# A change to a kernel

A Trainium2 kernel in Tile for eight cores. Each change is traced through the code before it is run; then its result is given, and at the end why.

## The inputs

From the reference program:

~~~python
kernel_name = 'mk_recurrent_d1_jaxref_r4_ee35cf'
_drawn_inputs = setup_float32
def setup_float32(seed: int=0):
    np.random.seed(seed)
    _w = jnp.asarray
    def _L0_attn_setup():
        import jax, jax.numpy as jnp
        import numpy as np
        N_HEADS = 16
        ROPE_BASE = 10000.0
        def _rope(x):
            B, L, H, Dh = x.shape
            half = Dh // 2
            inv_freq = 1.0 / ROPE_BASE ** (jnp.arange(0, half, dtype=jnp.float32) / half)
            ang = jnp.arange(L, dtype=jnp.float32)[:, None] * inv_freq[None, :]
            cos = jnp.concatenate([jnp.cos(ang), jnp.cos(ang)], axis=-1).astype(x.dtype)
            sin = jnp.concatenate([jnp.sin(ang), jnp.sin(ang)], axis=-1).astype(x.dtype)
            cos = cos[None, :, None, :]
            sin = sin[None, :, None, :]
            x1, x2 = (x[..., :half], x[..., half:])
            rot = jnp.concatenate([-x2, x1], axis=-1)
            return x * cos + rot * sin
        key = jax.random.key(0)
        k1, k2, k3 = jax.random.split(key, 3)
        B, L, D = (2, 512, 256)
        x = jax.random.normal(k1, (B, L, D), dtype=jnp.float32)
        w_qkv = jax.random.normal(k2, (3 * D, D), dtype=jnp.float32) * D ** (-0.5)
        w_out = jax.random.normal(k3, (D, D), dtype=jnp.float32) * D ** (-0.5)
        return {'x': x, 'w_qkv': w_qkv, 'w_out': w_out}
    _L0_attn_in = _L0_attn_setup()
    def _L0_ffn_setup():
        import jax, jax.numpy as jnp
        import numpy as np
        B, S, H, E, D = (4, 1024, 256, 8, 64)
        key = jax.random.key(0)
        k0, k1, k2, k3, k4 = jax.random.split(key, 5)
        scale_h = 1.0 / np.sqrt(H)
        scale_d = 1.0 / np.sqrt(D)
        return {'x': jax.random.normal(k0, (B, S, H), dtype=jnp.float32), 'gate_w': jax.random.normal(k1, (E, H), dtype=jnp.float32) * scale_h, 'wg': jax.random.normal(k2, (E, H, D), dtype=jnp.float32) * scale_h, 'wu': jax.random.normal(k3, (E, H, D), dtype=jnp.float32) * scale_h, 'wd': jax.random.normal(k4, (E, D, H), dtype=jnp.float32) * scale_d}
    _L0_ffn_in = _L0_ffn_setup()
    _d = {'L0_attn_x': _L0_attn_in['x'], 'L0_attn_w_qkv': _L0_attn_in['w_qkv'], 'L0_attn_w_out': _L0_attn_in['w_out'], 'L0_ffn_gate_w': _L0_ffn_in['gate_w'], 'L0_ffn_wg': _L0_ffn_in['wg'], 'L0_ffn_wu': _L0_ffn_in['wu'], 'L0_ffn_wd': _L0_ffn_in['wd']}
    _x0 = _d['L0_attn_x']
    _d['L0_attn_x'] = jax.random.normal(jax.random.fold_in(jax.random.key(0), 1), (2, 2048, 256), dtype=_x0.dtype)
    del _x0
    return _d
def setup_float32(seed=0):
    import zlib
    import numpy as np
    out = dict(_drawn_inputs(seed))
    spreads = {}
    factors = {}
    for name, (base, spread) in spreads.items():
        noise = np.random.default_rng([zlib.crc32(name.encode()), seed]).standard_normal(out[name].shape)
        drawn = base * np.exp(spread * noise) if base else spread * noise
        out[name] = jnp.asarray(drawn.astype(out[name].dtype))
    for name, factor in factors.items():
        out[name] = (out[name] * factor).astype(out[name].dtype)
    return out
def setup_inputs():
    return {k: jnp.asarray(v).astype(jnp.bfloat16) for k, v in setup_float32(0).items()}
~~~

## The kernel

This version passes the check below.

~~~python
import numpy as np
import ml_dtypes
import concourse.bass as bass
import concourse.tile as tile
from concourse import mybir
F32 = mybir.dt.float32
BF16 = mybir.dt.bfloat16
ALU = mybir.AluOpType
AF = mybir.ActivationFunctionType
AX = mybir.AxisListType
B, L, D = 2, 2048, 256
H, DH = 16, 16
E, FD = 8, 64
EPS = 1e-5
NCH = 4
RING = 3
RSUM_MIN, RSUM_MAX = 1e-36, 1e25
RUNS = [(0, 0, 512), (1, 0, 512), (2, 0, 256), (3, 0, 256), (2, 256, 256), (3, 256, 128), (3, 384, 64), (3, 448, 64)]
def input_shard_spec():
    return {"L0_attn_x": ("core_a", None, None)}
def _tables():
    half = DH // 2
    inv = (1.0 / np.float32(10000.0) ** (np.arange(half, dtype=np.float32) / half)).astype(np.float32)
    ang = np.arange(L, dtype=np.float32)[:, None] * inv[None, :]
    cos, sin = np.cos(ang), np.sin(ang)
    pos = np.arange(L).reshape(NCH, 128, 4).transpose(0, 2, 1).reshape(-1)
    c8, s8 = cos[pos].T, sin[pos].T
    c16, s16 = np.concatenate([c8, c8]), np.concatenate([s8, s8])
    tk = np.tile(np.concatenate([c16, s16]), (4, 1)).reshape(128, NCH, 512)
    cq = 0.25 * np.tile(np.concatenate([c16, c16]), (4, 1)).reshape(128, NCH, 512)
    sq = 0.25 * np.tile(np.concatenate([s16, s16]), (4, 1)).reshape(128, NCH, 512)
    tk = np.concatenate([tk, tk[:, :3]], axis=1)
    bf = ml_dtypes.bfloat16
    return tk.astype(bf), np.stack([cq, sq], axis=2).astype(bf)
def _expanders():
    keep = np.zeros((16, 16), np.float32)
    rot = np.zeros((16, 16), np.float32)
    for d in range(16):
        keep[d, d] = 1
    for d in range(8):
        rot[d + 8, d] = -1
        rot[d, d + 8] = 1
    out = np.zeros((4, 128, 128), np.float32)
    out[3] = np.eye(128)
    for h in range(4):
        for half in (0, 64):
            r, c = slice(half + h * 16, half + h * 16 + 16), h * 32
            for m, (a, b) in enumerate(((keep, keep), (rot, rot), (keep, rot))):
                out[m, r, c : c + 16] = a
                out[m, r, c + 16 : c + 32] = b
    return np.ascontiguousarray(out.transpose(1, 0, 2)).astype(ml_dtypes.bfloat16)
def _den_rows():
    sel = np.zeros((128, 260), np.float32)
    sel[:, 0:128] = np.eye(128)
    for m in range(128):
        sel[32 * (m // 32) + 16, 128 + m] = 1
    for h in range(4):
        sel[32 * h + 16, 256 + h] = 1
    return sel
def kernel(tc, ins, outs):
    nc = tc.nc
    x = ins["L0_attn_x"]
    wqkv, wout = ins["L0_attn_w_qkv"], ins["L0_attn_w_out"]
    gate, wg, wu, wd = (ins["L0_ffn_" + n] for n in ("gate_w", "wg", "wu", "wd"))
    out = outs[0]
    tk_np, cs_np = _tables()
    tk_d = nc.inline_tensor(tk_np, name="rope_k")
    cs_d = nc.inline_tensor(cs_np, name="rope_q")
    ex_d = nc.inline_tensor(_expanders(), name="expanders")
    sd_d = nc.inline_tensor(_den_rows(), name="den_rows")
    io_d = nc.inline_tensor(np.tile(np.arange(E, dtype=np.float32), (128, 4, 1)), name="iota_e")
    from contextlib import ExitStack
    with ExitStack() as es:
        const = es.enter_context(tc.sbuf_pool(name="const", bufs=1))
        work = es.enter_context(tc.sbuf_pool(name="work", bufs=2))
        pp = es.enter_context(tc.sbuf_pool(name="pp", bufs=6))
        ps_s = es.enter_context(tc.psum_pool(name="ps_s", bufs=RING))
        ps_o = es.enter_context(tc.psum_pool(name="ps_o", bufs=1))
        ps_m = es.enter_context(tc.psum_pool(name="ps_m", bufs=7 - 2 * RING))
        def misc(shape, dtype=F32):
            return ps_m.tile(shape, dtype, tag="m", name="m")
        pid = nc.sync.partition_id()
        xr = [const.tile([128, 4, 256], BF16, name=f"x{c}") for c in range(NCH)]
        w_sb = const.tile([128, 6, 256], BF16, name="w_sb")
        ex_sb = const.tile([128, 4, 128], BF16, name="ex_sb")
        ident = ex_sb[:, 3]
        tk = const.tile([128, NCH, 512], BF16, name="tk")
        cs = const.tile([128, 2, 512], BF16, name="cs")
        def load_x(c, ts=slice(0, 4)):
            off = nc.sync.snap(((pid + c) & 3) * 512)
            nc.sync.dma_start(
                out=xr[c][:, ts, :], in_=x[0, bass.ds(off, 512), :].rearrange("(p t) d -> p t d", t=4)[:, ts, :]
            )
        nc.scalar.dma_start(out=w_sb[:], in_=wqkv[:, :].rearrange("(b p) d -> p b d", p=128))
        load_x(0, slice(0, 2))
        load_x(0, slice(2, 4))
        nc.sync.dma_start(out=ex_sb[:], in_=ex_d[:, :, :])
        load_x(1)
        r = nc.sync.snap(pid & 3)
        nc.sync.dma_start(out=cs[:], in_=cs_d[:, bass.ds(r, 1), :, :].rearrange("p o a n -> p (o a) n"))
        nc.sync.dma_start(out=tk[:], in_=tk_d[:, bass.ds(r, NCH), :])
        for c in range(2, NCH):
            load_x(c)
        wout_sb = const.tile([128, 2, 256], BF16, name="wout_sb")
        nc.sync.dma_start(out=wout_sb[:], in_=wout[:, :].rearrange("(b p) d -> p b d", p=128))
        gate_sb = const.tile([E, 256], BF16, name="gate_sb")
        nc.sync.dma_start(out=gate_sb[:], in_=gate[:, :])
        iota = const.tile([128, 4, E], F32, name="iota")
        nc.sync.dma_start(out=iota[:], in_=io_d[:, :, :])
        selden = const.tile([128, 260], F32, name="selden")
        nc.sync.dma_start(out=selden[:], in_=sd_d[:, :])
        wg_sb = const.tile([128, 2, E, FD], BF16, name="wg_sb")
        wu_sb = const.tile([128, 2, E, FD], BF16, name="wu_sb")
        for kk in range(2):
            for src, dst in ((wg, wg_sb), (wu, wu_sb)):
                nc.sync.dma_start(
                    out=dst[:, kk], in_=src[:, kk * 128 : (kk + 1) * 128, :].rearrange("e p d -> p e d")
                )
        wd_sb = const.tile([128, 4, 256], BF16, name="wd_sb")
        nc.sync.dma_start(
            out=wd_sb[:], in_=wd[:, :, :].rearrange("e d h -> (e d) h").rearrange("(b p) h -> p b h", p=128)
        )
        mhalf = const.tile([128, 4], F32, name="mhalf")
        ones = const.tile([128, 512], BF16, name="ones")
        wx = [const.tile([128, 3, 2, 128], BF16, name=f"wx{g}") for g in range(4)]
        wvT = const.tile([128, 2, 256], BF16, name="wvT")
        woT = const.tile([128, 2, 256], BF16, name="woT")
        gwT = const.tile([128, 2, E], BF16, name="gwT")
        def expand_mm(g, ps, ms=range(3)):
            rows = slice(64 * (g % 2), 64 * (g % 2) + 64)
            for i, m in enumerate(ms):
                for kk in range(2):
                    nc.tensor.matmul(
                        ps[:, i, kk, :],
                        w_sb[rows, g // 2 + (2 if m == 2 else 0), kk * 128 : (kk + 1) * 128],
                        ex_sb[rows, m, :],
                        start=True,
                        stop=True,
                    )
        def expand(g):
            ps = ps_s.tile([128, 2, 512], F32, name="s")
            pv = ps[:].rearrange("p a (m k n) -> p (a m) k n", m=2, k=2)
            expand_mm(g, pv)
            return lambda: act_copy(wx[g][:], pv[:, 0:3])
        def expand_part(g, ms):
            ps = misc([128, len(ms), 2, 128])
            expand_mm(g, ps, ms)
            dve_copy(wx[g][:, ms.start : ms.stop], ps[:])
        def flip_mm(src, extra=0):
            bank = misc([128, 512])
            warm(extra, bank[:])
            ps = bank[:, 0:256].bitcast(BF16).rearrange("p (k n) -> p k n", k=2)
            for kk in range(2):
                for b in range(2):
                    nc.tensor.transpose(
                        ps[:, kk, b * 128 : (b + 1) * 128], src[:, b, kk * 128 : (kk + 1) * 128], ident
                    )
            return ps
        act_copy = lambda o, i: nc.scalar.copy(out=o, in_=i)
        dve_copy = lambda o, i: nc.vector.tensor_copy(out=o, in_=i)
        xnT = [const.tile([128, 2, 512], BF16, name=f"xnT{c}") for c in range(NCH)]
        va_all = const.tile([128, 16, H, 32], BF16, name="va")
        va = [va_all[:, 4 * c : 4 * c + 4] for c in range(NCH)]
        kT_all = const.tile([128, 4, NCH * 512], BF16, name="kT")
        kT = [[kT_all[:, g, c * 512 : c * 512 + 512] for c in range(NCH)] for g in range(4)]
        qT_all = const.tile([128, 4 * 512], BF16, name="qT")
        qT = [qT_all[:, g * 512 : g * 512 + 512] for g in range(4)]
        nmean0 = const.tile([128, 4], F32, name="nmean0")
        sts, mvs, rstds, xns = {}, {}, {}, {}
        def stats(c, ts=range(4)):
            if c not in sts:
                sts[c] = work.tile([128, 4, 6], F32, name="st")
            for t in ts:
                nc.vector.bn_stats(out=sts[c][:, t, :], in_=xr[c][:, t, :])
        def moments(c):
            st = sts.pop(c)
            mv = work.tile([128, 4, 2], F32, name="mv")
            for t in range(4):
                nc.vector.bn_aggr(out=mv[:, t, :], in_=st[:, t, :])
            nmean = work.tile([128, 4], F32, name="nmean")
            nc.vector.tensor_scalar(nmean[:], mv[:, :, 0], -1.0, None, ALU.mult)
            ve = work.tile([128, 4], F32, name="ve")
            rstd = work.tile([128, 4], F32, name="rstd")
            nc.gpsimd.tensor_scalar(ve[:], mv[:, :, 1], 1.0, EPS, ALU.mult, ALU.add)
            nc.gpsimd.tensor_tensor(out=rstd[:], in0=ve[:], in1=mhalf[:], op=ALU.pow)
            nmr = work.tile([128, 4], F32, name="nmr")
            nc.gpsimd.tensor_tensor(out=nmr[:], in0=nmean[:], in1=rstd[:], op=ALU.mult)
            rstds[c] = rstd, nmr
        mv0 = const.tile([128, 4, 2], F32, name="mv0")
        epst = const.tile([128, 1], F32, name="epst")
        mv1 = const.tile([128, 4, 2], F32, name="mv1")
        def stats_moments(c, mv, ts):
            st = work.tile([128, 4, 6], F32, name="st")
            for i, t in enumerate(ts):
                nc.vector.bn_stats(out=st[:, t, :], in_=xr[c][:, t, :])
                if i:
                    nc.vector.bn_aggr(out=mv[:, t - 1, :], in_=st[:, t - 1, :])
            nc.vector.bn_aggr(out=mv[:, ts[-1], :], in_=st[:, ts[-1], :])
        def root(var):
            std = work.tile([128, 4], F32, name="std")
            n = var.shape[1]
            nc.scalar.activation(std[:, 0:n], var, AF.Sqrt, bias=epst[:])
            return std[:, 0:n]
        def one_over(std):
            rstd = work.tile([128, 4], F32, name="rstd")
            nc.vector.reciprocal(rstd[:, 0 : std.shape[1]], std)
            return rstd
        xns[0] = [const.tile([128, 256], BF16, name=f"xn0_{t}") for t in range(4)]
        xns[1] = [const.tile([128, 256], BF16, name=f"xn1_{t}") for t in range(4)]
        nmean1 = const.tile([128, 4], F32, name="nmean1")
        def centred(c, t, rstd, eng=None):
            (eng or nc.gpsimd).tensor_scalar(
                xns[c][t][:], xr[c][:, t, :], (nmean0, nmean1)[c][:, t : t + 1], rstd, ALU.add, ALU.mult
            )
        def normed(c, engines="PPPP"):
            rstd, nmr = rstds.pop(c)
            xns[c] = xn = [const.tile([128, 256], BF16, name=f"xn{c}_{t}") for t in range(4)]
            for t in range(4):
                if engines[t] == "A":
                    nc.scalar.activation(
                        xn[t][:], xr[c][:, t, :], AF.Identity, bias=nmr[:, t : t + 1], scale=rstd[:, t : t + 1]
                    )
                else:
                    (nc.vector if engines[t] == "D" else nc.gpsimd).tensor_scalar(
                        xn[t][:], xr[c][:, t, :], rstd[:, t : t + 1], nmr[:, t : t + 1], ALU.mult, ALU.add
                    )
        def turn_mm(ps, xn, ts):
            for t in ts:
                for kk in range(2):
                    nc.tensor.transpose(
                        ps[:, kk, t * 128 : (t + 1) * 128], xn[t][:, kk * 128 : (kk + 1) * 128], ident
                    )
        def turn(c):
            ps = misc([128, 2, 512], BF16)
            turn_mm(ps, xns.pop(c), range(4))
            dve_copy(xnT[c][:], ps[:])
        def turn_first(spare):
            xn = xns.pop(0)
            ps = [misc([128, 2, 512], BF16), spare[:, 0:512].bitcast(BF16).rearrange("p (k n) -> p k n", k=2)]
            for i in range(2):
                turn_mm(ps[i], xn, (2 * i, 2 * i + 1))
            for i in range(2):
                cols = slice(i * 256, i * 256 + 256)
                dve_copy(xnT[0][:, :, cols], ps[i][:, :, cols])
        def project(dst, g, m, c, cols=slice(0, 512)):
            for kk in range(2):
                nc.tensor.matmul(dst, wx[g][:, m, kk, :], xnT[c][:, kk, cols], start=kk == 0, stop=kk == 1)
        def keys(g, c):
            ps = misc([128, 512])
            project(ps[:], g, 2, c)
            nc.vector.tensor_tensor(out=kT[g][c], in0=ps[:], in1=tk[:, c, :], op=ALU.mult)
        qtmps = {}
        def query_half(g, i):
            if i == 0:
                qtmps[g] = work.tile([128, 2, 512], F32, name="qtmp")
            ps = misc([128, 512])
            project(ps[:], g, i, 0)
            nc.vector.tensor_tensor(out=qtmps[g][:, i], in0=ps[:], in1=cs[:, i, :], op=ALU.mult)
            if i == 1:
                tmp = qtmps.pop(g)
                nc.gpsimd.tensor_tensor(out=qT[g], in0=tmp[:, 0], in1=tmp[:, 1], op=ALU.add)
        def values_mm(ps, c, ts):
            for i, t in enumerate(ts):
                for kk in range(2):
                    nc.tensor.matmul(
                        ps[:, i, :],
                        xnT[c][:, kk, t * 128 : (t + 1) * 128],
                        wvT[:, kk, :],
                        start=kk == 0,
                        stop=kk == 1,
                    )
        def values_out(ps, c, t0, n):
            dve_copy(
                va[c][:, t0 : t0 + n, :, 0:16].rearrange("p t h d -> p (t h) d"),
                ps.rearrange("p t (h d) -> p (t h) d", d=16),
            )
        def values(c, t2):
            ps = misc([128, 2, 256])
            values_mm(ps, c, (2 * t2, 2 * t2 + 1))
            values_out(ps[:], c, 2 * t2, 2)
        xT = const.tile([128, 2, 512], BF16, name="xT")
        oneh = const.tile([128, 4, E], F32, name="oneh")
        gsil = const.tile([128, 4, 256], F32, name="gsil")
        def router0():
            bank = misc([128, 512])
            warm(1, bank[:])
            ps = bank[:, 0:E].bitcast(BF16).rearrange("p (k n) -> p k n", k=2)
            for kk in range(2):
                nc.tensor.transpose(ps[:, kk, :], gate_sb[:, kk * 128 : (kk + 1) * 128], ident[0:E, 0:E])
            dve_copy(gwT[:], ps)
        def router1():
            ps = misc([128, 2, 512], BF16)
            for t in range(4):
                for kk in range(2):
                    nc.tensor.transpose(
                        ps[:, kk, t * 128 : (t + 1) * 128], xr[0][:, t, kk * 128 : (kk + 1) * 128], ident
                    )
            dve_copy(xT[:], ps[:])
        def router2():
            ps = misc([128, 5, E])
            for kk in range(2):
                nc.tensor.matmul(ps[:, 4, :], ones[:, 0:128], gwT[:, kk, :], start=kk == 0, stop=kk == 1)
            for t in range(4):
                for kk in range(2):
                    nc.tensor.matmul(
                        ps[:, t, :],
                        xT[:, kk, t * 128 : (t + 1) * 128],
                        gwT[:, kk, :],
                        start=kk == 0,
                        stop=kk == 1,
                    )
            raw = work.tile([128, 5, E], F32, name="raw")
            dve_copy(raw[:], ps[:])
            lg = work.tile([128, 4, E], F32, name="lg")
            for t in range(4):
                nc.vector.scalar_tensor_tensor(
                    out=lg[:, t, :],
                    in0=raw[:, 4, :],
                    scalar=nmean0[:, t : t + 1],
                    in1=raw[:, t, :],
                    op0=ALU.mult,
                    op1=ALU.add,
                )
            mx = work.tile([128, 4], F32, name="mx")
            nc.vector.tensor_reduce(out=mx[:], in_=lg[:], axis=AX.X, op=ALU.max)
            eq = work.tile([128, 4, E], F32, name="eq")
            nc.vector.tensor_tensor(
                out=eq[:], in0=lg[:], in1=mx[:].unsqueeze(2).to_broadcast([128, 4, E]), op=ALU.is_equal
            )
            nc.vector.scalar_tensor_tensor(
                out=eq[:], in0=eq[:], scalar=-float(E), in1=iota[:], op0=ALU.mult, op1=ALU.add
            )
            nc.vector.tensor_reduce(out=mx[:], in_=eq[:], axis=AX.X, op=ALU.min)
            nc.vector.tensor_tensor(
                out=oneh[:], in0=eq[:], in1=mx[:].unsqueeze(2).to_broadcast([128, 4, E]), op=ALU.is_equal
            )
        rgs, its, itTs = {}, {}, {}
        def expert_in(t, w):
            ps = misc([128, E, FD])
            for kk in range(2):
                nc.tensor.matmul(ps[:], xnT[0][:, kk, t * 128 : (t + 1) * 128], w[:, kk], start=kk == 0, stop=kk == 1)
            return ps
        def expert0(t):
            pg = expert_in(t, wg_sb)
            rgs[t] = rg = work.tile([128, E, FD], BF16, name="rg")
            nc.vector.scalar_tensor_tensor(
                out=rg[:],
                in0=pg[:],
                scalar=0.0,
                in1=oneh[:, t, :].unsqueeze(2).to_broadcast([128, E, FD]),
                op0=ALU.max,
                op1=ALU.mult,
            )
        def expert1(t):
            pu = expert_in(t, wu_sb)
            rg = rgs.pop(t)
            ru = work.tile([128, E, FD], BF16, name="ru")
            nc.vector.tensor_tensor(out=ru[:], in0=rg[:], in1=pu[:], op=ALU.mult)
            its[t] = it = work.tile([128, E * FD], BF16, name="it")
            nc.gpsimd.tensor_tensor(
                out=it[:], in0=ru[:].rearrange("p e d -> p (e d)"), in1=rg[:].rearrange("p e d -> p (e d)"), op=ALU.mult
            )
        def expert2(t0):
            ps = misc([128, 2, 4, 128], BF16)
            for i in range(2):
                it = its.pop(t0 + i)
                for b in range(4):
                    nc.tensor.transpose(ps[:, i, b, :], it[:, b * 128 : (b + 1) * 128], ident)
            itTs[t0] = itT = work.tile([128, 2, 4, 128], BF16, name="itT")
            dve_copy(itT[:], ps[:])
        ymoe = const.tile([128, 4, 256], F32, name="ymoe")
        def expert3(t0):
            itT = itTs.pop(t0)
            py = misc([128, 2, 256])
            for i in range(2):
                for b in range(4):
                    nc.tensor.matmul(py[:, i, :], itT[:, i, b, :], wd_sb[:, b, :], start=b == 0, stop=b == 3)
            dve_copy(ymoe[:, t0 : t0 + 2, :], py[:])
        def silu():
            th = const.tile([128, 4, 256], F32, name="th")
            nc.scalar.activation(th[:], ymoe[:], AF.Tanh, scale=0.5)
            nc.vector.scalar_tensor_tensor(
                out=gsil[:], in0=th[:], scalar=1.0, in1=ymoe[:], op0=ALU.add, op1=ALU.mult
            )
        attT_all = const.tile([128, 2 * 512], BF16, name="attT")
        attT = [attT_all[:, m * 512 : m * 512 + 512] for m in range(2)]
        atts = const.tile([128, 2, 4, 2, 4, 16], BF16, name="atts")
        qab = const.tile([128, 2, 512], BF16, name="qab")
        def score_mm(s, g, q0, qw, banks, j, qs=None):
            qs = qs or [qT[g]]
            for n, q in enumerate(qs):
                for b, (kts, h) in enumerate(banks):
                    rows = slice(32 * h, 32 * h + 32)
                    c, t = divmod(kts[j], 4)
                    nc.tensor.matmul(
                        s[:, b, j * qw : (j + 1) * qw],
                        kT[g][c][rows, t * 128 : (t + 1) * 128],
                        q[rows, q0 : q0 + qw],
                        start=n == 0,
                        stop=n == len(qs) - 1,
                    )
        def exp_tile(s):
            p = pp.tile([128, 2, 512], BF16, name="p")
            nc.scalar.activation(p[:], s[:], AF.Exp)
            return p
        def mix_mm(o, p, g, q0, qw, banks, j):
            cols = slice(q0, q0 + qw) if g == 0 else slice(0, qw)
            for b, (kts, h) in enumerate(banks):
                c, t = divmod(kts[j], 4)
                nc.tensor.matmul(
                    o[32 * h : 32 * h + 32, cols],
                    va[c][:, t, 4 * g + h, :],
                    p[:, b, j * qw : (j + 1) * qw],
                    start=kts[j] == 0 and (g, q0) != (0, 256),
                    stop=kts[j] == 15,
                    tile_position=(0, 32 * h),
                )
        def mix_turned(o, p, g, qw, banks, j):
            for b, (kts, h) in enumerate(banks):
                c, t = divmod(kts[j], 4)
                p0 = 64 * (h // 2)
                nc.tensor.matmul(
                    o[p0 : p0 + 64, h % 2, :],
                    p[:, b, j * qw : (j + 1) * qw],
                    va[c][:, t, 4 * g + h, :],
                    start=(kts[j], h % 2) == (0, 0),
                    stop=(kts[j], h % 2) == (15, 1),
                    tile_position=(0, p0),
                )
        oTs = {}
        rsum = const.tile([128, 4, 4, 4], F32, name="rsum")
        safe = const.tile([128, 8], BF16, name="safe")
        def in_range_few(i, rd):
            rows, n = slice(0, rd.shape[0]), rd.shape[1]
            hi = work.tile([128, n], F32, name="hi")
            nc.vector.tensor_scalar(hi[rows], rd, RSUM_MAX, None, ALU.is_le)
            nc.vector.scalar_tensor_tensor(
                out=safe[rows, i : i + n], in0=rd, scalar=RSUM_MIN, in1=hi[rows], op0=ALU.is_ge, op1=ALU.mult
            )
        def in_range():
            hi = work.tile([128, 1], F32, name="hi")
            lo = work.tile([128, 1], F32, name="lo")
            rd = rsum[:].rearrange("p g t h -> p (g t h)")
            nc.vector.tensor_reduce(out=hi[:], in_=rd, axis=AX.X, op=ALU.max)
            nc.vector.tensor_reduce(out=lo[:], in_=rd, axis=AX.X, op=ALU.min)
            nc.vector.tensor_scalar(hi[:], hi[:], RSUM_MAX, None, ALU.is_le)
            nc.vector.scalar_tensor_tensor(
                out=safe[:, 0:1], in0=lo[:], scalar=RSUM_MIN, in1=hi[:], op0=ALU.is_ge, op1=ALU.mult
            )
        def close_copy(o, g, q0, qw):
            oTs[g, q0] = oT = work.tile([128, qw], F32, name="oT")
            dve_copy(oT[:], o)
        def close_div(g, q0, qw, extra=0):
            oT = oTs.pop((g, q0))
            nq, n = max(qw // 128, 1), min(qw, 128)
            rows = slice(0, n)
            bank = misc([128, 512])[:]
            warm(extra, bank)
            ps = bank[rows, 0 : nq * 128].rearrange("p (t h d) -> p t h d", t=nq, h=4)
            for t in range(nq):
                nc.tensor.transpose(
                    ps[:, t].rearrange("p h d -> p (h d)"), oT[:, t * 128 : t * 128 + n], selden[:, 0:128]
                )
            rd = rsum[rows, g, q0 // 128 : q0 // 128 + nq, :]
            nc.vector.reciprocal(rd, ps[:, :, :, 16])
            nc.vector.tensor_tensor(
                out=atts[rows, g // 2, q0 // 128 : q0 // 128 + nq, g % 2],
                in0=ps[:, :, :, 0:16],
                in1=rd.unsqueeze(3).to_broadcast([n, nq, 4, 16]),
                op=ALU.mult,
            )
            return rd
        def close_turn(m, q0, qw, extra=0):
            bank = misc([128, 512])[:]
            warm(extra, bank)
            ps = bank[:, 0:256].bitcast(BF16)
            n = min(qw, 128)
            for t in range(max(qw // 128, 1)):
                nc.tensor.transpose(
                    ps[:, t * 128 : t * 128 + n],
                    atts[0:n, m, q0 // 128 + t].rearrange("p g h d -> p (g h d)"),
                    ident[0:n, 0:n],
                )
            dve_copy(attT[m][:, q0 : q0 + qw], ps[:, 0:qw])
        def turn_half():
            bank = misc([128, 512])[:]
            warm(2, bank)
            ps = bank[0:64, 0:32].bitcast(BF16)
            rows = slice(64, 128)
            nc.tensor.transpose(
                ps, atts[rows, 1, 3, 0].rearrange("p h d -> p (h d)"), ident[rows, rows], tile_position=(64, 0)
            )
            dve_copy(attT[1][0:64, 448:512], ps)
        def close_last(o):
            rd = work.tile([128, 2], F32, name="rd2")
            nc.vector.reciprocal(rd[:], o[:, :, 16])
            at = work.tile([128, 2, 16], BF16, name="at")
            nc.vector.tensor_tensor(
                out=at[:], in0=o[:, :, 0:16], in1=rd[:].unsqueeze(2).to_broadcast([128, 2, 16]), op=ALU.mult
            )
            in_range_few(1, rd[:])
            ps = ps_s.tile([128, 2, 1024], BF16, tag="s", name="s")
            for p0 in (0, 64):
                rows, c0 = slice(p0, p0 + 64), 64 + p0 // 2
                nc.tensor.transpose(
                    ps[c0 : c0 + 32, 0, 0:64],
                    at[rows].rearrange("p h d -> p (h d)"),
                    ident[rows, rows],
                    tile_position=(p0, c0),
                )
            dve_copy(attT[1][64:128, 448:512], ps[64:128, 0, 0:64])
        fin = [const.tile([128, nt, 256], BF16, name=f"fin{i}") for i, nt in enumerate((2, 1, 1))]
        fin.append(const.tile([128, 1, 264], BF16, name="fin3"))
        pys = {}
        def out_mm(q0, n, ms=range(2)):
            t, p0 = divmod(q0, 128)
            for m in ms:
                nc.tensor.matmul(
                    pys[t][p0 : p0 + n],
                    attT[m][:, q0 : q0 + n],
                    woT[:, m, :],
                    start=m == 0,
                    stop=m == 1,
                    tile_position=(0, p0),
                )
        def out_sum(q0, n):
            t, rows = q0 // 128, slice(q0 % 128, q0 % 128 + n)
            i, k = {0: (0, 0), 128: (0, 1), 256: (1, 0), 384: (2, 0), 448: (3, 0)}[q0]
            sg = work.tile([128, 256], BF16, name="sg")
            nc.vector.tensor_tensor(out=sg[rows], in0=pys[t][rows], in1=gsil[rows, t, :], op=ALU.mult)
            nc.vector.tensor_tensor(out=fin[i][rows, k, 0:256], in0=sg[rows], in1=xr[0][rows, t, :], op=ALU.add)
        def finish(q0, n, extra=0):
            bank = misc([128, 512])
            warm(extra, bank[:])
            pys[q0 // 128] = bank[:, 0:256]
            out_mm(q0, n)
            out_sum(q0, n)
        every = [const.tile([128, 8, 256 * nt], BF16, name=f"every{i}") for i, nt in enumerate((2, 1, 1))]
        every.append(const.tile([128, 8, 264], BF16, name="every3"))
        def gather():
            parts = []
            for i, (q0, qw) in enumerate(((0, 256), (256, 128), (384, 64), (448, 64))):
                t0, nt = q0 // 128, max(1, qw // 128)
                rows = slice(q0 % 128, q0 % 128 + min(qw, 128))
                mine = fin[i][rows].rearrange("p t d -> p (t d)")
                parts.append((every[i][rows], mine, rows, slice(t0, t0 + nt)))
            with tc.collective(
                replica_groups=[list(range(8))], shared_outs=[dst for dst, _, _, _ in parts], sems=len(parts)
            ) as cc:
                for sem, (dst, mine, _, _) in zip(cc.sems, parts):
                    cc.remote_dma_broadcast_einops(dst, mine, remote_sem=sem, repeat="R p f -> S p R f")
                for sem, (dst, _, _, _) in zip(cc.sems, parts):
                    cc.wait_inc(sem, 16, acquire=[dst])
            for dst, _, rows, ts in parts:
                nt = ts.stop - ts.start
                nc.sync.dma_start(
                    out=out[:, :, :].rearrange("b (r p t) d -> p (b r) t d", r=4, t=4)[rows, :, ts, :],
                    in_=dst[:, :, 0 : nt * 256].rearrange("p r (t d) -> p r t d", d=256),
                )
        hmask = const.tile([128, 4], F32, name="hmask")
        at_all = const.tile([128, 2 * 4 * 128], BF16, name="at_all")
        def slow_head(qs, ks, vs):
            ss = [ps_s.tile([128, 2, 512], F32, name="s") for _ in range(2)]
            nmx = work.tile([128, 3], F32, name="nmx")
            for c in range(NCH):
                nc.tensor.matmul(
                    ss[c // 2][:, c % 2, :], qs[:], ks[:, c * 512 : c * 512 + 512], start=True, stop=True
                )
            for j in range(2):
                nc.vector.tensor_reduce(
                    out=nmx[:, j : j + 1], in_=ss[j][:].rearrange("p a n -> p (a n)"), axis=AX.X, op=ALU.max
                )
            nc.vector.tensor_tensor(out=nmx[:, 2:3], in0=nmx[:, 0:1], in1=nmx[:, 1:2], op=ALU.max)
            nc.vector.tensor_scalar(nmx[:, 2:3], nmx[:, 2:3], -1.0, None, ALU.mult)
            o = ps_o.tile([128, 32], F32, tag="o", name="o")
            for j in range(2):
                p = pp.tile([128, 2, 512], BF16, name="p")
                nc.scalar.activation(p[:], ss[j][:], AF.Exp, bias=nmx[:, 2:3])
                pt = misc([128, 8, 128], BF16)
                for k in range(8):
                    nc.tensor.transpose(pt[:, k, :], p[:, k // 4, (k % 4) * 128 : (k % 4) * 128 + 128], ident)
                pts = work.tile([128, 8, 128], BF16, name="pts")
                dve_copy(pts[:], pt[:])
                for k in range(8):
                    kt = 8 * j + k
                    nc.tensor.matmul(o[:], pts[:, k, :], vs[:, kt, :], start=kt == 0, stop=kt == 15)
            rd = work.tile([128, 1], F32, name="rd1")
            nc.vector.reciprocal(rd[:], o[:, 16:17])
            at = work.tile([128, 16], BF16, name="at1")
            nc.vector.tensor_scalar(at[:], o[:, 0:16], rd[:], None, ALU.mult)
            return at
        def slow_path():
            with tc.For_i(0, 64, 1) as i:
                qs = work.tile([128, 128], BF16, name="qs")
                ks = work.tile([128, NCH * 512], BF16, name="ks")
                vs = work.tile([128, 16, 32], BF16, name="vs")
                nc.gpsimd.tensor_tensor(
                    out=qs[:],
                    in0=qT_all[:, bass.ds((i & 60) * 32, 128)],
                    in1=hmask[:, bass.ds(i & 3, 1)].to_broadcast([128, 128]),
                    op=ALU.mult,
                )
                nc.gpsimd.tensor_copy(
                    out=ks[:], in_=kT_all[:].rearrange("p g n -> p (g n)")[:, bass.ds((i & 48) * 128, NCH * 512)]
                )
                nc.gpsimd.tensor_copy(
                    out=vs[:],
                    in_=va_all[:].rearrange("p t h d -> p t (h d)")[:, :, bass.ds((i & 48) * 8 + (i & 3) * 32, 32)],
                )
                at = slow_head(qs, ks, vs)
                nc.gpsimd.tensor_copy(
                    out=at_all[:, bass.ds((i & 32) * 16 + (i & 12) * 32 + (i & 16) * 4 + (i & 3) * 16, 16)], in_=at[:]
                )
            with tc.For_i(0, 8, 1) as i:
                at = work.tile([128, 128], BF16, name="at2")
                nc.gpsimd.tensor_copy(out=at[:], in_=at_all[:, bass.ds(i * 128, 128)])
                ps = misc([128, 128], BF16)
                nc.tensor.transpose(ps[:], at[:], ident)
                turned = work.tile([128, 128], BF16, name="turned")
                dve_copy(turned[:], ps[:])
                nc.gpsimd.tensor_copy(out=attT_all[:, bass.ds(i * 128, 128)], in_=turned[:])
            for q0, n in ((0, 128), (128, 128), (256, 128), (384, 64), (448, 64)):
                finish(q0, n)
            gather()
        def later(f, *args):
            return lambda: f(*args)
        def warm(n, ps=None):
            if ps is None:
                ps = misc([128, 512])[:]
            for _ in range(n):
                nc.tensor.matmul(ps, ones[:, 0:128], ones[:], start=True, stop=True)
        ET = mybir.EngineType
        es.enter_context(tc.manual_schedule(engines={ET.PE, ET.DVE, ET.Pool, ET.Activation}))
        nc.gpsimd.memset(ones[:], 1.0)
        nc.gpsimd.memset(epst[:], EPS)
        nc.gpsimd.memset(mhalf[:], -0.5)
        nc.gpsimd.memset(rsum[:, 3, 3, :], 1.0)
        nc.gpsimd.memset(safe[:], 1.0)
        for c in range(NCH):
            nc.gpsimd.memset(va[c][:, :, :, 16:32], 1.0)
        junk = const.tile([128, 2], F32, name="junk")
        nc.scalar.activation(junk[:, 0:1], epst[:], AF.Sqrt)
        warm(9)
        copies = [expand(0), expand(1)]
        wv_ps = flip_mm(w_sb[:, 4:6, :])
        stats_moments(0, mv0, range(4))
        std = root(mv0[:, :, 1])
        nc.gpsimd.tensor_scalar(nmean0[:], mv0[:, :, 0], -1.0, 0.0, ALU.mult, ALU.add)
        act_copy(wvT[:], wv_ps)
        spare = ps_s.tile([128, 1024], F32, tag="s", name="s")
        warm(3, spare[:, 0:512])
        for f in copies:
            f()
        stats_moments(1, mv1, range(1))
        rstd = one_over(std)
        for t in range(4):
            centred(0, t, rstd[:, t : t + 1], nc.vector if t < 3 else None)
        turn_first(spare)
        stats_moments(1, mv1, range(1, 2))
        std = root(mv1[:, 0:2, 1])
        nc.scalar.activation(junk[:, 1:2], epst[:], AF.Exp)
        nc.gpsimd.tensor_scalar(nmean1[:, 0:2], mv1[:, 0:2, 0], -1.0, 0.0, ALU.mult, ALU.add)
        def rope(dst, ps, table):
            nc.vector.tensor_tensor(out=dst, in0=ps, in1=table, op=ALU.mult)
        halves = [slice(0, 256), slice(256, 512)]
        qps = [ps_s.tile([128, 2, 512], F32, name="s") for _ in range(2)]
        kps = [misc([128, 256])[:], qps[1][:, 1, 0:256]]
        for i, cols in enumerate(halves):
            for m, ps in enumerate((qps[i][:, 0, 0:256], qps[i][:, 0, 256:512], kps[i])):
                project(ps, 0, m, 0, cols)
        for i, cols in enumerate(halves):
            for m in range(2):
                rope(qab[:, m, cols], qps[i][:, 0, m * 256 : m * 256 + 256], cs[:, m, cols])
            rope(kT[0][0][:, cols], kps[i], tk[:, 0, cols])
            if i == 0:
                rstd = one_over(std)
                for t in range(2):
                    centred(1, t, rstd[:, t : t + 1])
        def chunk1():
            stats_moments(1, mv1, range(2, 4))
            nc.gpsimd.tensor_scalar(nmean1[:, 2:4], mv1[:, 2:4, 0], -1.0, 0.0, ALU.mult, ALU.add)
            ve = work.tile([128, 4], F32, name="ve")
            rstd = work.tile([128, 4], F32, name="rstd")
            nc.gpsimd.tensor_scalar(ve[:, 0:2], mv1[:, 2:4, 1], 1.0, EPS, ALU.mult, ALU.add)
            nc.gpsimd.tensor_tensor(out=rstd[:, 0:2], in0=ve[:, 0:2], in1=mhalf[:, 0:2], op=ALU.pow)
            for t in range(2):
                centred(1, 2 + t, rstd[:, t : t + 1])
        def wo_flip():
            nc.vector.tensor_scalar(woT[:], flip_mm(wout_sb, 2), 0.5, None, ALU.mult)
        def k(g, c):
            return later(keys, g, c)
        def q(g, i):
            return later(query_half, g, i)
        def v(c, t2):
            return later(values, c, t2)
        def e(n, t):
            return later((expert0, expert1, expert2, expert3)[n], t)
        def n(c):
            return later(turn, c)
        def div(*args):
            return later(close_div, *args)
        def back(*args):
            return later(close_turn, *args)
        hot = later(warm, 2)
        def fin_mm(q0):
            return later(finish, q0, 128, 1)
        side = [[n(1), v(0, 1)], [k(0, 1), k(1, 0)], [v(1, 0)], [n(2)], [v(1, 1)], [k(0, 2)], [n(3)], [v(2, 0)]]
        side += [[k(0, 3)], [v(2, 1)], [q(1, 0)], [v(3, 0)], [q(1, 1)], [v(3, 1)], [k(1, 1)], [router0, router1]]
        x2a, x3a = (later(expand_part, g, range(2)) for g in (2, 3))
        x2b, x3b = (later(expand_part, g, range(2, 3)) for g in (2, 3))
        side += [[div(0, 0, 512, 2)], [x2a], [router2, x2b], [k(1, 2)], [k(1, 3)], [wo_flip, x3b], [e(0, 0)], [e(1, 0)]]
        side += [[q(2, 0)], [q(2, 1)], [e(0, 1)], [k(2, 0)], [x3a], [k(2, 1)], [k(2, 2)], [k(2, 3)]]
        side += [[div(1, 0, 512)], [q(3, 0)], [q(3, 1)], [e(1, 1)], [k(3, 0)], [k(3, 1)], [e(0, 2)], [k(3, 2)]]
        side += [[div(2, 0, 256, 2)], [e(2, 0)], [k(3, 3)], [e(1, 2)], [e(0, 3)], [e(1, 3)], [e(3, 0)], [e(2, 2)]]
        side += [[div(3, 0, 256, 2)], [back(1, 0, 256, 4)], [e(3, 2)], [back(0, 0, 512, 2)]]
        side += [[fin_mm(0)], [fin_mm(128)], [hot], [hot]]
        side += [[div(2, 256, 256, 2)], [turn_half], [hot], [div(3, 256, 128, 2)]]
        tiles = []
        for g, q0, qw in RUNS:
            nkb = 512 // qw
            tl = [
                (g, q0, qw, [(list(range(m * nkb, (m + 1) * nkb)), h) for h in (hh, hh + 1)])
                for m in range(16 // nkb)
                for hh in (0, 2)
            ]
            if g == 0:
                tl[0:4] = [(0, qh, 256, [([0, 1], h) for h in (hh, hh + 1)]) for qh in (0, 256) for hh in (0, 2)]
            if q0 == 448:
                tl = [(*t[:3], [(t[3][0][0], h) for h in hs]) for t, hs in zip(tl, ((0, 2), (1, 3), (0, 2), (1, 3)))]
            tiles += [(*t, i == 0, i >= len(tl) - 2) for i, t in enumerate(tl)]
        def tail1():
            in_range()
            in_range_few(3, close_div(3, 384, 64, 2)[:, 0])
        def tail2():
            pys[3] = misc([128, 256])
            out_mm(384, 64)
            out_mm(448, 64, (0,))
            out_sum(384, 64)
        o = None
        side += [[fin_mm(256)], [tail1], [], []]
        scored = {}
        def score(ids):
            ids = [i for i in ids if i < len(tiles)]
            for i in ids:
                scored[i] = ps_s.tile([128, 2, 512], F32, name="s")
            for i in ids:
                g, q0, qw, banks, _, _ = tiles[i]
                for j in range(512 // qw):
                    score_mm(scored[i], g, q0, qw, banks, j, [qab[:, 0], qab[:, 1]] if i < 5 else None)
        score([0, 1])
        chunk1()
        values(0, 0)
        score([2])
        nc.gpsimd.tensor_tensor(out=qT[0], in0=qab[:, 0], in1=qab[:, 1], op=ALU.add)
        stats(2, range(2))
        for i in range(0, len(tiles), 2):
            b = i // 2
            g, q0, qw, banks, opens, closes = tiles[i]
            p = [exp_tile(scored.pop(i)), exp_tile(scored.pop(i + 1))]
            if b == 52:
                silu()
            score([i + 3, i + 4])
            if b == 60:
                close_turn(1, 256, 128)
            if b == 62:
                close_turn(1, 384, 64)
            if opens:
                o = ps_o.tile([128, qw if b else 512] if b < 62 else [128, 2, 32], F32, tag="o", name="o")[:]
            if b < 62:
                for j in range(512 // qw):
                    for kk in range(2):
                        mix_mm(o, p[kk], g, q0, qw, tiles[i + kk][3], j)
            else:
                for kk in range(2):
                    for j in range(512 // qw):
                        mix_turned(o, p[kk], g, qw, tiles[i + kk][3], j)
                    if (b, kk) == (62, 0):
                        tail2()
            if closes and b < 63:
                close_copy(o, g, q0, qw)
            for f in side[b]:
                f()
            if b == 0:
                stats(2, (2, 3))
                moments(2)
                normed(2)
            if b == 1:
                stats(3)
                moments(3)
                normed(3)
                nc.gpsimd.memset(hmask[:], 0.0)
                for h in range(4):
                    nc.gpsimd.memset(hmask[32 * h : 32 * h + 32, h : h + 1], 1.0)
        close_last(o)
        count = ps_s.tile([128, 2, 512], F32, name="s")
        nc.tensor.matmul(count[:, 0, 0:8], ones[:, 0:128], safe[:], start=True, stop=True)
        out_mm(448, 64, (1,))
        nc.vector.tensor_scalar(fin[3][64:128, 0, 256:264], count[64:128, 0, 0:8], 127.5, None, ALU.is_ge)
        out_sum(448, 64)
        gather()
        worst = const.tile([128, 1], BF16, name="worst")
        nc.vector.tensor_reduce(out=worst[64:128], in_=every[3][64:128, :, 256:264], axis=AX.XY, op=ALU.min)
        nc.tensor.matmul(count[0:1, 1, 0:1], worst[64:128], ones[64:128, 0:1], start=True, stop=True)
        unsafe = const.tile([128, 1], mybir.dt.int32, name="unsafe")
        nc.vector.tensor_scalar(unsafe[0:1], count[0:1, 1, 0:1], 63.5, None, ALU.is_lt)
        flag = nc.values_load(unsafe[0:1], min_val=0, max_val=1)
        with tc.If(flag > 0, preferred_fallthrough_block=False):
            slow_path()
~~~

## The check

Each version is built for the chip and then run in the instruction-level simulator with its race detector on. The run must end, and the outputs must be finite and agree with the reference within bounds. A version can fail by a data race, a semaphore race, a deadlock, NaN or inf, wrong values, a read of memory that it has not written, or a refusal by the build. The simulator fills memory that was never written with NaN and refuses most reads of bytes that still belong to an earlier tile. Tile gives a tile its slot at its first write; tiles of one tag take their slots in the order in which the code first writes them, while other ready work may be reordered; a deadlock over slots is found when the kernel is built.

## Change 1, to the kernel above

~~~diff
--- before.py
+++ after.py
@@ -683,8 +683,9 @@
             rstd = work.tile([128, 4], F32, name="rstd")
             nc.gpsimd.tensor_scalar(ve[:, 0:2], mv1[:, 2:4, 1], 1.0, EPS, ALU.mult, ALU.add)
             nc.gpsimd.tensor_tensor(out=rstd[:, 0:2], in0=ve[:, 0:2], in1=mhalf[:, 0:2], op=ALU.pow)
+            stats(2, range(2))
             for t in range(2):
-                centred(1, 2 + t, rstd[:, t : t + 1])
+                centred(1, 2 + t, rstd[:, t : t + 1], nc.vector)
         def wo_flip():
             nc.vector.tensor_scalar(woT[:], flip_mm(wout_sb, 2), 0.5, None, ALU.mult)
         def k(g, c):
@@ -704,8 +705,8 @@
         hot = later(warm, 2)
         def fin_mm(q0):
             return later(finish, q0, 128, 1)
-        side = [[n(1), v(0, 1)], [k(0, 1), k(1, 0)], [v(1, 0)], [n(2)], [v(1, 1)], [k(0, 2)], [n(3)], [v(2, 0)]]
-        side += [[k(0, 3)], [v(2, 1)], [q(1, 0)], [v(3, 0)], [q(1, 1)], [v(3, 1)], [k(1, 1)], [router0, router1]]
+        side = [[n(1)], [k(0, 1), v(0, 1)], [v(1, 0)], [n(2)], [v(1, 1)], [k(0, 2)], [n(3)], [v(2, 0)]]
+        side += [[k(0, 3)], [v(2, 1), k(1, 0)], [q(1, 0)], [v(3, 0)], [q(1, 1)], [v(3, 1)], [k(1, 1)], [router0, router1]]
         x2a, x3a = (later(expand_part, g, range(2)) for g in (2, 3))
         x2b, x3b = (later(expand_part, g, range(2, 3)) for g in (2, 3))
         side += [[div(0, 0, 512, 2)], [x2a], [router2, x2b], [k(1, 2)], [k(1, 3)], [wo_flip, x3b], [e(0, 0)], [e(1, 0)]]
@@ -752,7 +753,6 @@
         values(0, 0)
         score([2])
         nc.gpsimd.tensor_tensor(out=qT[0], in0=qab[:, 0], in1=qab[:, 1], op=ALU.add)
-        stats(2, range(2))
         for i in range(0, len(tiles), 2):
             b = i // 2
             g, q0, qw, banks, opens, closes = tiles[i]
~~~

### Trace

1. Hunks in order.
   - Hunk 1: in `chunk1`, `stats(2, range(2))` comes between the Pool `pow` and the `centred` loop. That loop, which writes `xns[1][2]` and `xns[1][3]`, gets `nc.vector` as its engine. Tags: `st`, `ve`, `rstd`.
   - Hunk 2: `v(0, 1)` goes from `side[0]` to `side[1]`, behind `k(0, 1)`. `k(1, 0)` goes from `side[1]` to `side[9]`, behind `v(2, 1)`. Touched: `va[0]` tiles 2 and 3, `kT[1][0]`, and the single-slot PSUM tag `m`.
   - Hunk 3: the old `stats(2, range(2))` after the qT[0] add is removed.

2. Does the side list still align? The first line has 8 entries and the second has 8, as before, so `side[16]` is still the `div(0, 0, 512, 2)` entry. No later entry shifts.

3. When is `va[0]` tile 2 first read? `tl[0:4]` replaces the first four g=0 tiles by kts `[0, 1]`, with q0=0 for tiles 0,1 and q0=256 for tiles 2,3. So b=0 and b=1 read only va[0] tiles 0 and 1, which `values(0, 0)` writes before the loop. At b=2, tiles 4 and 5 have m=2, so `mix_mm` reads `va[0][:, 2]`; b=3 reads tile 3. `v(0, 1)` runs at the end of b=1, before b=2's mix in program order, so the read has a recorded writer. One more entry of delay would have been too late; this one is not. Columns 16:32 come from the early Pool memset.

4. Does `k(0, 1)` stay early enough? At b, `score([i + 3, i + 4])` scores tiles 2b+3 and 2b+4. b=1 scores tiles 5,6 (m=2,3, chunk 0). b=2 scores tiles 7,8, and tile 8 is kt 4, chunk 1. `k(0, 1)` is still in `side[1]`, after `n(1)` in `side[0]` wrote `xnT[1]`. It still stands first in its entry.

5. When is `kT[1][0]` first read? The g=1 run starts at tile 32, scored when i+4=32, at b=14. `k(1, 0)` is at b=9. Its inputs are `wx[1]`, filled by `copies`, `xnT[0]`, which is a const tile written only by `turn_first`, and `tk[:, 0, :]`. `q(1, 0)` and `q(1, 1)` at b=10 and b=12 also precede b=14. `k(1, 1)` at b=14 serves tile 40, scored at b=18. The slow path reads kT only after the loop.

6. Tag `m` has `7 - 2 * RING` = 1 slot. Could the new order hold two live tiles? `keys` writes its bank with PE and reads it with one DVE multiply; `values` fills its bank and `values_out` reads it. Each use ends before the next first write in program order, so entries 1 and 9 each take the slot in turn. The earlier `kps[0]` is last read by `rope`, before `values(0, 0)`.

7. Tag `st`, two slots. First writes: chunk 0, chunk 1 t=0, t=1, t=2..3, then `stats(2)`, then `stats(3)`. The fifth takes the slot of the third, whose last `bn_aggr` is already earlier on DVE. The `sts[2]` tile stays live until `moments(2)` in b=0, which first gets rows 2 and 3 from `stats(2, (2, 3))`. The sixth, in b=1, takes the fourth's slot, finished in `chunk1`. All four rows are written before `bn_aggr` reads them. `xr[2]` is loaded by `load_x(2)`, earlier in the code.

8. DVE now waits on Pool inside `chunk1`; is there a cycle? DVE order: bn_stats and bn_aggr for mv1[2:4], two bn_stats of chunk 2, then two `centred`. Pool order: `centred(1, 0..1)`, negated means, `ve`, `pow`. Pool waits only on DVE work ahead of the new wait (`one_over`, mv1), and the `pow` needs nothing from `centred`. PE's `values(0, 0)` waits on earlier DVE reads, and `score([2])` on the qps[1] ropes, also earlier. No cycle appears.

9. Are the operands legal? `tensor_scalar` on DVE with bf16 SBUF input and two [128, 1] fp32 pointers, `nmean1` and `rstd`: the Trainium skill's VectorE page requires two pointer scalars to share a dtype, and both are F32. Everything starts at partition 0. `nmean1[:, 2:4]` and `rstd[:, 0:2]` are written by Pool beforehand, and Tile generates the cross-engine semaphores. The `xns[1][2..3]` tiles are const, read by `turn(1)` later. The arithmetic, add then mult, is unchanged.

10. The riskiest new access is b=2's read of `va[0][:, 2]`; `[k(0, 1), v(0, 1)]` in `side[1]` closes it. No fault was found in order, slots or operands. Forecast: the version passes.

Verdict before the run: it passes the check (chance of passing: 96 in 100).

### Result

The version passed the check.

## Why change 1 passed

A near version read memory that it had not written, or went out of bounds:

~~~text
concourse.bass_interp.WorkerFailure: Worker process crashed during simulation: 1 (exit code 1), 2 (exit code 1), 3 (exit code 1), 4 (exit code 1), 5 (exit code 1), 6 (exit code 1), 7 (exit code 1), 8 (exit code 1)
Worker 1 raised RuntimeError: Attempt to read data for sbuf tensor kT_161 (id: 35) accessed memory that's uninitialized
(The other workers' errors are in this exception's `raised`, and on stderr.)
~~~

From that version to this one:

~~~diff
--- before.py
+++ after.py
@@ -707,5 +707,5 @@
             return later(finish, q0, 128, 1)
         side = [[n(1)], [k(0, 1), v(0, 1)], [v(1, 0)], [n(2)], [v(1, 1)], [k(0, 2)], [n(3)], [v(2, 0)]]
-        side += [[k(0, 3)], [v(2, 1)], [q(1, 0)], [v(3, 0)], [q(1, 1)], [v(3, 1)], [k(1, 0), k(1, 1)], [router0, router1]]
+        side += [[k(0, 3)], [v(2, 1), k(1, 0)], [q(1, 0)], [v(3, 0)], [q(1, 1)], [v(3, 1)], [k(1, 1)], [router0, router1]]
         x2a, x3a = (later(expand_part, g, range(2)) for g in (2, 3))
         x2b, x3b = (later(expand_part, g, range(2, 3)) for g in (2, 3))
~~~

The place where the near version broke is `kT[1][0]`, whose producer `k(1, 0)` was pushed back from `side[1]`. The loop body runs `score([i + 3, i + 4])` before `for f in side[b]: f()`, so a score at trip b sees only side work of trips up to b-1.

The g=0 run has 32 tiles, so tile 32 is the first with g=1. It is scored when i = 28, which is b=14, and reads `kT[g][c]` with c = 0. The line `[v(2, 1), k(1, 0)]` is entry 9, five trips earlier.

The near version put it in `[k(1, 0), k(1, 1)]`, entry 14. There the score of tile 32 precedes the write in the same trip, so Tile had no earlier writer to order it after. Its message, "sbuf tensor kT_161 ... uninitialized", names the tensor that holds this slice. `k(1, 0)` is the only call that the two versions place differently, so the pair is this matmul and the late `keys(1, 0)`. `k(1, 1)` stands in entry 14 in both versions and is safe: tile 40, its first reader, is scored at b=18.

The rule comes from the code's order and is confirmed by the message. The other moved producer, `v(0, 1)`, sits in entry 1 and is first read by the b=2 mix.

The trace in hindsight. The forecast was right. Step 5 decided it: tile 32 scored at b=14, `k(1, 0)` at b=9; the recount agrees, and the near version's failure is tied to the same read. Steps 3 and 4 also recount correctly: tiles 4 and 5 have m=2, and tile 8 is kt 4, scored at b=2. Step 7's `st` order and step 8's PE waits agree with the code.

Step 10 ranked the `va[0]` read riskiest, one trip of margin against five for `kT[1][0]`. The pass, build included, settles the doubts over the `m` and `st` slots and the DVE wait on Pool for the check; it settles nothing about the chip.

To carry over. When a producer is moved later in a per-trip side list, find the trip that first issues its reader, and whether that reader is issued before the side list within the trip. Here the look-ahead score makes entry 13 the last safe one for `k(1, 0)`.
